# A change to a kernel

A Trainium2 kernel in raw Bass. Each change is traced through the code before it is run; then its result is given, and at the end why.

## The inputs

From the reference program:

~~~python
kernel_name = 'mk_xattn_ffn_d2_seqx_r2_1b20c8'
~~~

The reference program's inputs, by name, type and shape:

~~~text
x: float32 [8, 512, 512]
ctx_1024: float32 [8, 120, 512]
L0_xattn_Wq: float32 [512, 512]
L0_xattn_bq: float32 [512]
L0_xattn_Wk: float32 [512, 512]
L0_xattn_bk: float32 [512]
L0_xattn_Wv: float32 [512, 512]
L0_xattn_bv: float32 [512]
L0_ffn_rhs: float32 [512, 512]
L1_xattn_w_q: float32 [512, 512]
L1_xattn_w_k: float32 [512, 512]
L1_xattn_w_v: float32 [512, 512]
L1_xattn_w_o: float32 [512, 512]
L1_ffn_gate_w: float32 [9, 512]
L1_ffn_dyn_gate_w: float32 [8, 256, 512]
L1_ffn_dyn_up_w: float32 [8, 256, 512]
L1_ffn_dyn_down_w: float32 [8, 512, 256]
L1_ffn_sh_gate_w: float32 [1, 1024, 512]
L1_ffn_sh_up_w: float32 [1, 1024, 512]
L1_ffn_sh_down_w: float32 [1, 512, 1024]
~~~

## The kernel

This version passes the check below. Parts that the changes do not touch are left out, as marked.

~~~python
import concourse.bass as bass
from concourse import mybir
from contextlib import ExitStack
import math
f32 = mybir.dt.float32
f16 = mybir.dt.float16
bf16 = mybir.dt.bfloat16
u32 = mybir.dt.uint32
ALU = mybir.AluOpType
ACT = mybir.ActivationFunctionType
AX = mybir.AxisListType
P = 128
B, S, D = 8, 512, 512
J = 120
T = B * S
NT = T // P
# ... lines 17 to 19 left out
HEADS, DH = 16, 32
HC = P // DH
E = 8
IE, IS = 256, 1024
CAP = 640
# ... lines 25 to 27 left out
CT = CAP // P
# ... lines 29 to 36 left out
def need(eng, sem, n):
    if isinstance(n, int) and n <= 0:
        return
    if isinstance(sem, Again):
        sem, n = sem.handle, sem.reached + n
    eng.wait_ge(sem, n)
class Again:
    def __init__(self, handle, reached):
        self.handle, self.reached = handle, reached
# ... lines 46 to 52 left out
class Scope:
# ... lines 54 to 56 left out
    def sb(self, name, shape, dt=f32):
        return self.ctx.enter_context(self.nc.sbuf_tensor(self.stage + name, shape, dt))
    def ps(self, name, shape, dt=f32):
        return self.ctx.enter_context(self.nc.psum_tensor(self.stage + name, shape, dt))
    def sem(self, name):
        handle = self.nc.alloc_semaphore(self.stage + name)
        Scope.semaphores.append(handle)
        return handle
# ... lines 65 to 72 left out
        last = pe.matmul(out, lhs(a, k), rhs(b, k), start=n == 0, stop=n == len(terms) - 1)
# ... lines 74 to 91 left out
    def before(self, dve, u, read=None):
# ... lines 93 to 112 left out
def front(g, io, m, banks):
    LEAD, LAG = 8, 7
    NH = JB // 2
    KN, QS = HC * KC * J, HC * KC * P // 2
# ... lines 117 to 131 left out
    rsum = m.sb("rsum", [P, 4, 1])
    rinv = m.sb("rinv", [P, 4, 1])
    pT = g.late(8 * D + 2 * J, [P, 2, 2, P], f16)
    lst = m.sb("lst", [P, 4, 6])
# ... lines 136 to 140 left out
    scale = m.sb("scale", [P, 4, 1])
# ... lines 142 to 145 left out
    yq = g.late(7 * D, [P, D])
# ... lines 147 to 179 left out
    ctx_in, bias_in = [m.sem(f"ctx_in{n}") for n in range(2)], m.sem("bias_in")
# ... lines 181 to 185 left out
    b_hi, b_lo, b_prod, col_mm, col_ok, dot_ok, cb_hi, cb_lo = (
        m.sem(n) for n in ("b_hi", "b_lo", "b_prod", "col_mm", "col_ok", "dot_ok", "cb_hi", "cb_lo"))
    m_mm, m_hi, m_lo, b_mm, b_ok = (m.sem(n) for n in ("m_mm", "m_hi", "m_lo", "b_mm", "b_ok"))
    j_mm, j_f, j_hi, j_lo = (m.sem(n) for n in ("j_mm", "j_f", "j_hi", "j_lo"))
    id0, memsets, consts, rounds = m.sem("id0"), m.sem("memsets"), m.sem("consts"), m.sem("rounds")
    r_s1, r_s2, r_q, r_dg, r_mm, r_out, r_bc, r_b = (
        m.sem(n) for n in ("r_s1", "r_s2", "r_q", "r_dg", "r_mm", "r_out", "r_bc", "r_b"))
    k_out = m.sem("k_out")
    id16_ok = m.sem("id16_ok")
    zero_out = m.sem("zero_out")
# ... lines 196 to 209 left out
    def counted(kinds, n):
        return sum(kind in kinds for kind, _ in jobs[:n + 1])
# ... lines 212 to 231 left out
    def sync(sp):
        def half(n):
# ... lines 234 to 259 left out
        weight("L1_wqT")
        sp.wait_ge(memsets, 2)
        for n in range(CAP // P):
# ... lines 263 to 268 stand in the diff
            tiles(3 + n, slice(16 + 4 * n, 20 + 4 * n))
        for h in range(2):
            sp.wait_ge(j_hi, upto("k1", h))
            sp.wait_ge(j_lo, upto("k1", h))
            for b in range(TB * h, TB * h + TB):
                rows = io["k_rows"][b].rearrange("p q (k n) -> p (q k) n", k=KC)
                sp.dma_start(rows, g.k1[:, :, :, b * J:(b + 1) * J].rearrange("p q k n -> p (q k) n")).then_inc(k_out, 16)
        sp.wait_ge(k_out, 16 * B)
        packed_keys(sp, g, io, 0)
    def gpsimd(pool):
        pool.memset(g.ident[:, :], 0.0).then_inc(id0, 1)
        pool.memset(ones, 1.0).then_inc(memsets, 1)
        pool.memset(eps4[:, :], EPS).then_inc(consts, 1)
        pool.memset(half4[:, :], -0.5).then_inc(consts, 1)
        pool.memset(gain4[:, :], SC0 / WS).then_inc(consts, 1)
        pool.memset(g.half[:, :], -0.5).then_inc(consts, 1)
        pool.memset(g.eps[:, :], EPS).then_inc(consts, 1)
        pool.memset(g.one[:, :], 1.0).then_inc(consts, 1)
        pool.memset(g.ws[:, :], WS).then_inc(consts, 1)
        pool.wait_ge(id0, 1)
        pool.affine_select(out=g.ident[:, :], in_=g.ident[:, :], compare_op=ALU.not_equal, fill=1.0,
                           base=0, pattern=[[-1, P]], channel_multiplier=1).then_inc(id0, 1)
        pool.memset(yq[:, :], 0.0).then_inc(memsets, 1)
        pool.wait_ge(consts, 7)
# ... lines 293 to 301 left out
        def first_residual(u):
            if live(u):
                pool.wait_ge(a["y_ok"], u + 1)
                pool.tensor_tensor(g.x[:, u, :], g.x[:, u, :], y[:, u % 2], ALU.add).then_inc(a["x_new"], 1)
        def inverse_root(u):
            if live(u):
# ... lines 308 to 312 left out
                pool.tensor_tensor(lrstd[:, e], lve[:, e], g.half[:, 0:1], ALU.pow).then_inc(q["root"], 1)
        def row_scale(u):
            if live(u):
                e = u % 4
                pool.wait_ge(q["root"], u + 1)
                pool.wait_ge(q["scale"], u + 1)
                need(pool, q["y_ok"], u - 3)
                pool.tensor_tensor(ysc[:, e], scale[:, e], lrstd[:, e], ALU.mult).then_inc(q["ysc"], 1)
        def second_residual(u):
            if live(u):
                pool.wait_ge(q["y_ok"], u + 1)
# ... lines 324 to 333 left out
    def scalar(act):
# ... lines 335 to 371 left out
        def job_high(n):
            kind, ix = jobs[n]
            rows, cols = shape(kind)
            hi = job_parts(kind, ix)[0]
# ... lines 376 to 461 left out
    def vector(dve):
# ... lines 463 to 493 left out
        def first_keys_low(mm):
            hi, lo = m0_parts(mm, 0)
# ... lines 496 to 535 left out
        def job_low(n):
            kind, ix = jobs[n]
            rows, cols = shape(kind)
            hi, lo = job_parts(kind, ix)
# ... lines 540 to 574 left out
        def maximum(u):
            if live(u):
                dve.wait_ge(a["sim"], u + 1)
                dve.tensor_reduce(nmax[:, u % 4], sim[:, u % 2], AX.X, ALU.max, negate=True).then_inc(a["max"], 1)
# ... lines 579 to 582 left out
        def inverse_sum(u):
            if live(u):
                dve.wait_ge(a["exp"], u + 1)
                need(dve, a["y_ok"], u - 3)
                dve.reciprocal(rinv[:, u % 4], rsum[:, u % 4]).then_inc(a["sum"], 1)
        def second_statistics(u):
            if live(u):
                dve.wait_ge(a["x_new"], u + 1)
                dve.bn_stats(lst[:, u % 4], g.x[:, u, :]).then_inc(q["stats"], 1)
        def second_aggregate(u):
            if live(u):
# ... lines 594 to 596 left out
                dve.bn_aggr(lmv[:, u % 4], lst[:, u % 4]).then_inc(q["aggr"], 1)
        def largest(u):
            if live(u):
                dve.wait_ge(q["xc"], u + 1)
                dve.tensor_reduce(amax[:, u % 4], xc[:, :], AX.X, ALU.max, apply_absolute_value=True).then_inc(q["amax"], 1)
        def row_scale(u):
            if live(u):
                dve.wait_ge(q["amax"], u + 1)
                need(dve, q["ysc"], u - 3)
                dve.tensor_scalar(scale[:, u % 4], amax[:, u % 4], 1e-12 * EPS ** 0.5, -1 / 127.0, ALU.max,
                                  ALU.mult).then_inc(q["scale"], 1)
        def inverse_scale(u):
            if live(u):
                dve.wait_ge(q["scale"], u + 1)
                need(dve, q["xr"], u - 3)
                dve.reciprocal(inv[:, u % 4], scale[:, u % 4]).then_inc(q["inv"], 1)
        def rescaled(u):
            if live(u):
# ... lines 615 to 621 stand in the diff
        def step(t):
            if -8 <= t < -4:
                first_keys_low(t + 8)
# ... lines 625 to 672 left out
        dve.wait_ge(bias_in, 48)
        dve.tensor_copy(bsp[:, 0], bqk[:, :, :]).then_inc(b_hi, 1)
        dve.tensor_tensor(bprod[:, :], bqk[:, 0, :], bqk[:, 1, :], ALU.mult).then_inc(b_prod, 1)
# ... lines 676 to 691 left out
    def tensor(pe):
        for half in range(2):
# ... lines 694 to 810 left out
        def outputs(u):
            if live(u):
                b = u // TB
                if u == 0:
                    pe.wait_ge(r_b, 1)
# ... lines 816 to 821 left out
        def integers_transposed(u):
            if live(u):
# ... lines 824 to 827 left out
                if u == 0:
                    pe.wait_ge(id16_ok, 1)
# ... lines 830 to 864 left out
                keys(ring[mm][:, 0:NH], mm, 0, 1).then_inc(m_mm, 1)
            yield from step(t)
        return step_first
# ... lines 868 to 874 stand in the diff
    done.a, done.q, done.j_mm, done.j_hi, done.j_lo, done.jobs = a, q, j_mm, j_hi, j_lo, counted(REAL, NJ - 1)
    return done
def tokens(eng, g, io, b, c, done):
    for i in range(TB):
        src = io["xt_tiles"][b * TB + i, :, :].rearrange("p (a n) -> p a n", n=P)
        eng.dma_start(g.xs[:, c, :, :, i * P:(i + 1) * P].rearrange("p q k n -> p (q k) n"), src).then_inc(done, 16)
def attention1(g, io, m, banks, f):
    LEAD, LAG = 6, 5
    PLACE = (1, 0, 2, 3)
    SM = 7 * D + KC * HC * J
# ... lines 885 to 891 left out
    rsum = g.early(SM + 2 * HEADS, [P, 2, HEADS])
# ... lines 893 to 916 left out
    def sync(sp):
        sp.wait_ge(f.j_mm, f.jobs)
        sp.dma_start(gwf[:, :, :], io["gwT"].rearrange("(k p) n -> p k n", p=P)).then_inc(gw_in, 16)
        def step(t):
            if live(t) and t % TB == 3:
                b = t // TB
                if b + 1 < B:
                    need(sp, c4["s_mm"], KC * TB * b)
                    if b == 0:
                        sp.wait_ge(f.a["exp"], NT)
                        sp.wait_ge(f.q["y_ok"], NT)
# ... lines 928 to 1001 left out
    def vector(dve):
# ... lines 1003 to 1073 left out
        def logits(u):
# ... lines 1075 to 1169 left out
    def tensor(pe):
# ... lines 1171 to 1246 left out
        def product(u, half):
            if not live(u):
                return
            if half == 0:
# ... lines 1251 to 1253 left out
                if u == 0:
                    pe.wait_ge(f.q["y_ok"], NT)
# ... lines 1256 to 1302 left out
    done = State()
    done.steps = range(-LEAD, NT + LAG)
    done.engines = sync, gpsimd, scalar, vector, tensor
    done.xs_in, done.w_lo, done.rows_out, done.gt_out = xs_in, w_lo, rows_out, gt_out
    done.q_mm, done.q_lo, done.xt_mm, done.y_mm, done.of, done.g_tr, done.g_lo, done.l_mm, done.l_ok = (
# ... lines 1308 to 1313 stand in the diff
BIG = 1e30
OFF = float(1 << 20)
class Route:
    def __init__(self, sem, g):
        word = [6 * D + IS // P * D]
        def sb(shape, dt=f32):
            tile = g.land(word[0], shape, dt)
            word[0] += math.prod(shape[1:]) // (2 if dt == bf16 else 1)
            return tile
        A = lambda name: sb([P, NT, E])
        V = lambda name: sb([P, NT, 1])
# ... lines 1325 to 1336 stand in the diff
        tri = sb([P, P], bf16)
# ... lines 1338 to 1376 stand in the diff
                act.activation(ex[:, :, :], diff[:, :, :], ACT.Exp, scale=-1 / WS).then_inc(exp_out.handle, 1)
            if unit == 2 * TOPK:
                for k in range(1, TOPK):
                    need(act, exp_in, TOPK + k)
                    act.activation(pk[k - 1][:, :, :], pk[k - 1][:, :, :], ACT.Exp, scale=1 / WS).then_inc(exp_out.handle, 1)
            if unit == 2 * TOPK + 5:
# ... lines 1383 to 1389 stand in the diff
        def counted_wait(pe):
            need(pe, counted, 1)
        def pieces(dve, bank):
            chained = [0]
            def link(ins):
                chained[0] += 1
                ins.then_inc(done.handle, 1)
                need(dve, done, chained[0])
# ... lines 1398 to 1404 stand in the diff
            link(ts(rev[:, :, :], erow[:, :, :], -1.0, float(E), ALU.mult, ALU.add))
            for k in range(TOPK):
                link(reduce(thr[k][:, :, :], sm[:, :, :], AX.X, ALU.max))
                link(tt(eq[:, :, :], sm[:, :, :], wide(thr[k]), ALU.is_equal))
                link(tt(pr[:, :, :], eq[:, :, :], rev[:, :, :], ALU.mult))
                link(reduce(mx[:, :, :], pr[:, :, :], AX.X, ALU.max))
# ... lines 1411 to 1416 left out
                ts(diff[:, :, :], fac[:, :, :], 0.0, None, ALU.max).then_inc(exp_in.handle, 1)
# ... lines 1418 to 1428 left out
            for k in range(1, TOPK):
                tt(pk[k - 1][:, :, :], thr[k][:, :, :], thr[0][:, :, :], ALU.subtract).then_inc(exp_in.handle, 1)
# ... lines 1431 to 1449 left out
            dve.tensor_copy(selb[:, :, :], sel[:, :, :]).then_inc(sel_ok.handle, 1)
# ... lines 1451 to 1454 left out
            dve.tensor_copy(counts[:, :, :, :], bank).then_inc(counted.handle, 1)
# ... lines 1456 to 1470 left out
            tt(full[:, :, :], full[:, :, :], mx[:, :, 0:1].to_broadcast([P, NT, E + 1]), ALU.subtract).then_inc(exp_in.handle, 1)
            yield
            need(dve, exp_out, 2 * TOPK)
            link(reduce(z[:, :, :], full[:, :, :], AX.X, ALU.add))
            link(reduce(sd[:, :, :], full[:, :, 0:E], AX.X, ALU.add))
            link(dve.reciprocal(z[:, :, :], z[:, :, :]))
            link(ts(z[:, :, :], z[:, :, :], 1 / (WS * HS), None, ALU.mult))
            link(tt(g.gsh[:, :, :], full[:, :, E:E + 1], z[:, :, :], ALU.mult))
            link(tt(sd[:, :, :], sd[:, :, :], z[:, :, :], ALU.mult))
# ... lines 1480 to 1499 stand in the diff
    sp.dma_start(to[:, 0:KC * IE].rearrange("p (k n) -> p k n", k=KC),
                 io["dyn_gT"][e, :, :].rearrange("(k p) n -> p k n", p=P)).then_inc(done.handle, 16)
    sp.dma_start(to[:, KC * IE:2 * KC * IE].rearrange("p (k n) -> p k n", k=KC),
                 io["dyn_uT"][e, :, :].rearrange("(k p) n -> p k n", p=P)).then_inc(done.handle, 16)
    sp.dma_start(to[:, 2 * KC * IE:WN].rearrange("p (k n) -> p k n", k=IE // P),
                 io["dyn_dT"][e, :, :].rearrange("(k p) n -> p k n", p=P)).then_inc(done.handle, 16)
def gather_rows(pool, g, io, e):
    for n in range(CT):
        pool.indirect_dma_start(
            out=g.ex_rows[:, e % 2, n, :], out_offset=None, in_=io["xn_rows"],
            in_offset=bass.IndirectOffsetOnAxis(ap=g.ex_slots[:, e * CT + n, 0:1], axis=0)).then_inc(g.ex_x_in[e % 2].handle, 16)
def shared(g, io, sem, banks, f, t):
    NC = IS // P
    HS2 = S // 2
    SEVEN = 3 * NC
# ... lines 1515 to 1526 left out
    c1, u2, u3, u4 = (g.old(30 * D + n * HS2, [P, HS2]) for n in range(4))
    tok = g.old(20 * D, [P, 2, 2, 4, 2, HS2], f16)
    t_raw, t_new = g.old(16 * D, [P, 2, S]), g.old(18 * D, [P, 4, HS2])
    ps_g, ps_u, ps_y = (banks[0], banks[2]), (banks[1], banks[3]), banks[4:8]
    part = [[b[:, n * HS2:(n + 1) * HS2] for b in banks[0:4]] for n in range(2)]
    s = {n: sem() for n in ("g_mm", "u_mm", "silu", "hf", "h_hi", "h_lo", "d_mm", "y_ok", "warm", "wd_hi", "wd_lo", "kept", "w0_hi", "w0_lo",
# ... lines 1533 to 1542 stand in the diff
        if b <= SEVEN // NC:
            need(eng, s["u_mm"], NC * b)
        else:
            need(eng, s["prod"], 7 * NC * b - 7 * SEVEN)
    def sync(sp):
        def step(b):
            if 0 <= b < B - 1:
# ... lines 1550 to 1555 stand in the diff
                    cs = slice(n * NC // 2, (n + 1) * NC // 2)
                    sp.dma_start(wd_raw[:, cs], down_rows[:, cs]).then_inc(wd_in[n].handle, 16)
                return
            if b >= 1:
                for i in range(TB):
                    need(sp, s["y_ok"], TB * (b - 1) + i + 1)
                    sp.dma_start(io["out"][bass.ds(((b - 1) * TB + i) * P, P), :], res[:, i]).then_inc(out_done.handle, 16)
            if b < B:
# ... lines 1564 to 1566 left out
                need(sp, out_done, 16 * TB * b)
                sp.dma_start(res[:, :, :], io["x_rows"][b * S:(b + 1) * S, :].rearrange("(i p) n -> p i n", p=P)) \
                    .then_inc(s["back"].handle, 16)
            if b == 0:
                for c in range(NC):
# ... lines 1572 to 1577 stand in the diff
        need(sp, t.xt_mm, NT)
        step(-1)
        yield
        for b in range(B + 1):
            step(b)
            yield "rows" if b == B - 1 else None
    def gpsimd(pool):
        need(pool, t.y_mm, NT)
        need(pool, t.o_mm, KC * NT)
        need(pool, t.l_mm, NT)
        need(pool, t.g_tr, NT)
# ... lines 1589 to 1598 stand in the diff
    def scalar(act):
        need(act, t.q_mm, NT)
        need(act, t.w_lo, B)
        act.activation(sg[:, 0, 0:1], g.half[:, 0:1], ACT.Silu).then_inc(s["warm"].handle, 1)
# ... lines 1603 to 1610 left out
        for v in range(SEVEN):
# ... lines 1612 to 1614 left out
            act.activation(sg[:, c % 2], ps_g[c % 2][:, :], ACT.Silu, scale=1 / WS).then_inc(s["silu"].handle, 1)
# ... lines 1616 to 1618 left out
            if v - 1 in SUMS_AT:
                n = SUMS_AT[v - 1]
                need(act, s["sums"], 5 * n + 4)
                act.activation(sums[:, 0, :, :, n * P:(n + 1) * P], s_new[:, :, :, :], ACT.Copy, scale=WS).then_inc(s["sums_hi"].handle, 1)
# ... lines 1623 to 1625 left out
            if b == 0:
# ... lines 1627 to 1629 left out
                act.activation(wd[:, 0, c], wd_raw[:, c], ACT.Copy, scale=WS).then_inc(s["wd_hi"].handle, 1)
            if b == 1 and c == 1:
                need(act, s["d_mm"], NC)
                need(act, s["wd_lo"], NC)
                for i in range(TB):
                    act.activation(kept[:, i], ps_y[i][:, :], ACT.Copy).then_inc(s["kept"].handle, 1)
            yield
        need(act, s["sums"], 5 * NC)
        for v in range(SEVEN, B * NC):
# ... lines 1639 to 1647 left out
            if b == B - 1 and c < 3:
                need(act, g.ex_w_in[0], 48)
                act.activation(g.ex_w0[:, 0, PARTS[c]], g.ex_raw[:, 0, PARTS[c]], ACT.Copy, scale=WS).then_inc(s["w0_hi"].handle, 1)
# ... lines 1651 to 1656 left out
    def vector(dve):
        pieces = routing.pieces(dve, bank)
        tt, stt = dve.tensor_tensor, dve.scalar_tensor_tensor
# ... lines 1660 to 1667 left out
        def token_sums(b):
            d = b % 2
            chained = [14 * (b - 3)]
            def link(ins):
                chained[0] += 1
                ins.then_inc(s["tok_new"].handle, 1)
                need(dve, s["tok_new"], chained[0])
# ... lines 1675 to 1692 left out
        def weight_sums(n):
            made = 5 * n
            def link(ins):
                nonlocal made
                made += 1
                ins.then_inc(s["sums"].handle, 1)
                need(dve, s["sums"], made)
# ... lines 1700 to 1718 left out
        for v in range(SEVEN):
# ... lines 1720 to 1724 left out
            stt(hf[:, c % 2], ps_u[c % 2][:, :], HS / WS, sg[:, c % 2], ALU.mult, ALU.mult).then_inc(s["hf"].handle, 1)
            yield
            low(v)
            if b == 0:
                need(dve, s["wd_hi"], c + 1)
                stt(wd[:, 1, c], wd_raw[:, c], WS, wd[:, 0, c], ALU.mult, ALU.subtract).then_inc(s["wd_lo"].handle, 1)
            if v == 2 * NC - 1:
                need(dve, s["kept"], TB)
                need(dve, s["back"], 16)
                for i in range(TB):
                    stt(res[:, i], kept[:, i], gsh[:, i, :], res[:, i], ALU.mult, ALU.add).then_inc(s["y_ok"].handle, 1)
            if v == 2 * NC + 1:
                rows(1, range(TB))
            if v - 1 in SUMS_AT:
                next(begun)
# ... lines 1740 to 1746 stand in the diff
                    coming[0] = token_sums(b + 1)
                for n in range((2, 3, 1)[v - TOK_AT]):
                    next(coming[0])
            yield
        for v in range(SEVEN, B * NC):
# ... lines 1752 to 1756 left out
            tt(u2[:, :], part[0][1], c1[:, :], ALU.add).then_inc(s["mix"].handle, 1)
            need(dve, s["prod"], 7 * w + 3)
            need(dve, s["mix"], 7 * w + 1)
            tt(u3[:, :], part[0][2], u2[:, :], ALU.add).then_inc(s["mix"].handle, 1)
# ... lines 1761 to 1763 left out
            tt(u4[:, :], part[0][3], u2[:, :], ALU.add).then_inc(s["mix"].handle, 1)
            need(dve, s["mix"], 7 * w + 2)
            need(dve, s["hf"], v)
            tt(up[:, HS2:S], part[0][3], u3[:, :], ALU.add).then_inc(s["mix"].handle, 1)
            ahead(b, c)
            if b == B - 1 and c < 3:
                need(dve, s["w0_hi"], c + 1)
                stt(g.ex_w0[:, 1, PARTS[c]], g.ex_raw[:, 0, PARTS[c]], WS, g.ex_w0[:, 0, PARTS[c]],
# ... lines 1772 to 1777 stand in the diff
            need(dve, s["prod"], 7 * w + 6)
            tt(up[:, 0:HS2], part[1][2], u3[:, :], ALU.add).then_inc(s["mix"].handle, 1)
            need(dve, s["prod"], 7 * w + 7)
            need(dve, s["mix"], 7 * w + 3)
            tt(gate[:, HS2:S], part[1][3], u4[:, :], ALU.add).then_inc(s["mix"].handle, 1)
# ... lines 1783 to 1787 left out
            stt(hf[:, c % 2], up[:, :], HS / WS, sg[:, c % 2], ALU.mult, ALU.mult).then_inc(s["hf"].handle, 1)
# ... lines 1789 to 1794 left out
    def tensor(pe):
# ... lines 1796 to 1819 left out
        for v in range(SEVEN):
# ... lines 1821 to 1835 left out
            if v == BORROW:
                routing.counted_wait(pe)
# ... lines 1838 to 1848 left out
        for v in range(SEVEN, B * NC):
# ... lines 1850 to 1861 left out
            else:
                need(pe, s["mix"], 7 * w - 2)
            product(part[0][0], lambda a, k: g.wgu[:, k, a, cs], lambda q, k: xT[:, d, q, k, left])
            if w == 0:
                need(pe, s["hf"], v - 1)
            else:
                need(pe, s["mix"], 7 * w - 6)
            product(part[0][1], lambda a, k: sums[:, a, 1, k, cs], lambda q, k: tok[:, d, q, 1, k, :])
            if w == 0:
                need(pe, s["silu"], v)
            else:
                need(pe, s["mix"], 7 * w - 1)
            product(part[0][2], lambda a, k: sums[:, a, 2, k, cs], lambda q, k: tok[:, d, q, 2, k, :])
            if w == 0:
                need(pe, s["hf"], v)
# ... lines 1877 to 1882 stand in the diff
            need(pe, s["mix"], 7 * w + 2)
            product(part[1][2], lambda a, k: g.wgu[:, KC + 2 + k, a, cs], lambda q, k: tok[:, d, q, 3, k, :])
            need(pe, s["mix"], 7 * w + 4)
            product(part[1][3], lambda a, k: sums[:, a, 3, k, cs], lambda q, k: xT[:, d, q, 2 + k, right])
        for v in range(B * NC - 2, B * NC):
# ... lines 1888 to 1890 left out
    done = State()
    done.engines = sync, gpsimd, scalar, vector, tensor
    done.w0_hi, done.w0_lo, done.mix, done.y_ok = (s[n] for n in ("w0_hi", "w0_lo", "mix", "y_ok"))
    done.mixed = done.all_products = 7 * (B * NC - SEVEN)
    done.products = s["prod"]
    return done
def experts(g, io, sem, banks, f):
    TURNED = 2
    PARTED = slice(0, TURNED * P), slice(TURNED * P, CAP)
# ... lines 1900 to 1902 left out
    raw, xg, res, lst = g.ex_raw, g.ex_rows, g.ex_res, g.ex_slots
# ... lines 1904 to 1920 left out
    def slot(u, n):
# ... lines 1922 to 1926 left out
    def sync(sp):
        def rows_turned(u, c, n):
# ... lines 1929 to 1933 left out
            sp.dma_start_transpose(xT[:, c, :, :, n * P:(n + 1) * P].rearrange("p q k n -> p (q k) n"),
                                   halves[:, slot(u, n)].rearrange("p q n -> p (q n)")).then_inc(turned.handle, 16)
# ... lines 1936 to 1954 left out
    def gpsimd(pool):
        def step(e, d):
# ... lines 1957 to 1961 left out
            if ok(u):
                c = (d + 1) % 2
                need(pool, s["added"], 16 * CT * u)
                for n in range(CT):
                    need(pool, s["y_ok"], CT * u + n + 1)
                    pool.indirect_dma_start(
                        out=io["out"], out_offset=bass.IndirectOffsetOnAxis(ap=lst[:, u * CT + n, 0:1], axis=0),
                        in_=res[:, c, n, :], in_offset=None, compute_op=ALU.add).then_inc(s["added"].handle, 16)
# ... lines 1970 to 1976 left out
    def scalar(act):
        def silu(u, n):
# ... lines 1979 to 1982 left out
            act.activation(sg[:, n % 2, cols], ps_g[n % 2][:, cols], ACT.Silu, scale=1 / WS).then_inc(s["silu"].handle, 1)
# ... lines 1984 to 1989 left out
        def rows_high(u, c, n):
            if n >= TURNED:
                need(act, x_in[c], 16 * CT * (u // 2 + 1))
                slot_free(act, u, n)
                act.activation(halves[:, slot(u, n), 0], xg[:, c, n], ACT.Copy).then_inc(s["xt_hi"].handle, 1)
# ... lines 1995 to 1998 left out
            act.activation(xT[:, c, 0, :, n * P:(n + 1) * P], ps_x[n % 2][:, :, :], ACT.Copy).then_inc(s["xt_hi"].handle, 1)
        def output(u, c, i):
            need(act, s["y_mm"], CT * u + i + 1)
# ... lines 2002 to 2008 stand in the diff
                need(act, s["u_mm"], 4 * (u - 1))
            if n == 2:
                need(act, s["y_mm"], CT * (u - 1))
            act.activation(w[c][:, 0, PARTS[n]], raw[:, c, PARTS[n]], ACT.Copy, scale=WS).then_inc(s["w_hi"].handle, 1)
# ... lines 2013 to 2040 left out
    def vector(dve):
        def unit(u, d, n):
            v = 4 * u + n
            h, i = UNITS[n]
            cols, wide = PARTED[h], slice(0, width(h))
# ... lines 2046 to 2158 left out
def stages(nc, g, io):
    with ExitStack() as ctx:
        banks = [Scope(nc, ctx, "bank").ps(f"{n}", [P, D]) for n in range(8)]
        first = front(g, io, Scope(nc, ctx, "front"), banks)
        free = list(first.again)
        def sem():
            return Again(*free.pop())
# ... lines 2166 to 2176 stand in the diff
        def both(eng, n, join, after):
            begin = first.engines[n](eng)
            step, finish = second.engines[n](eng)
# ... lines 2180 to 2222 left out
def program(nc, io, out):
    Scope.semaphores = []
    with ExitStack() as ctx:
# ... lines 2226 to 2229 left out
        g.half = m.sb("half", [P, 1])
# ... lines 2231 to 2234 left out
        g.logits = m.sb("logits", [P, NT, E + 1])
# ... lines 2236 to 2239 left out
        half = g.wgu[:, 0:KC].rearrange("p k q n -> p (k q n)"), g.wgu[:, KC:2 * KC].rearrange("p k q n -> p (k q n)")
# ... lines 2241 to 2244 left out
        io = dict(io, out=out)
        io["xn_rows"] = nc.dram_tensor("xn_rows", [T + CAP, D], f32, kind="Internal").ap()
        io["x_rows"] = nc.dram_tensor("x_rows", [T, D], f32, kind="Internal").ap()
# ... lines 2248 to 2254 stand in the diff
            EARLY, LATE = KC * JB + KC * D, 9 * D
            land = a.sb("land", [P, 18 * D + KN + QN + EARLY + LATE])
            def view(region):
                def at(word, shape, dt=f32):
                    wide = dt in (f32, u32, mybir.dt.int32)
                    words = math.prod(shape[1:]) if wide else math.prod(shape[1:]) // 2
                    flat = region[:, word:word + words]
                    flat = flat if dt == f32 else flat.bitcast(dt)
# ... lines 2263 to 2280 left out
            g.queries = g.place[:, KN:KN + QN].bitcast(f16).rearrange("p (s r n) -> p s r n", s=2, r=HC)
            g.simb, g.rs = g.place[:, KN:KN + JB], g.place[:, 2 * D:3 * D]
            g.early, g.late = view(early), view(late)
            g.old = view(g.x[:, :, :].rearrange("p t n -> p (t n)"))
            g.ex_raw, g.ex_rows = g.land(6 * D, [P, 2, WN]), g.land(18 * D, [P, 2, CT, D])
# ... lines 2286 to 2291 stand in the diff
    import numpy as np
    c = np.ascontiguousarray
    def chunks(v):
        return c(v.reshape(KC, P).T)
# ... lines 2296 to 2315 left out
    io = {name: nc.dram_tensor("in_" + name, v.shape, mybir.dt.from_np(v.dtype), kind="ExternalInput").ap()
          for name, v in arrays.items()}
# ... lines 2318 to 2321 left out
~~~

## The check

Each version is built for the chip and then run in the instruction-level simulator with its race detector on. The run must end, and the outputs must be finite and agree with the reference within bounds. A version can fail by a data race, a semaphore race, a deadlock, NaN or inf, wrong values, a read of memory that it has not written, or a refusal by the build. The simulator fills memory that was never written with NaN and refuses most reads of bytes that still belong to an earlier tile.

## Change 1, to the kernel above

~~~diff
--- before.py
+++ after.py
@@ -263,6 +263,8 @@
             rows = slice(T + n * P, T + (n + 1) * P)
             sp.dma_start(io["xn_rows"][rows, :], yq).then_inc(zero_out, 16)
             sp.dma_start(io["out"][rows, :], yq).then_inc(zero_out, 16)
+        sp.dma_start(io["row_weights"][T * E:, :].rearrange("(p n) c -> p (n c)", p=P),
+                     yq[:, 0:CAP * E // P]).then_inc(zero_out, 16)
         for n, name in enumerate(("L1_wvT", "L1_wkT", "L1_wqT", "L1_woT")):
             sp.wait_ge(w_lo, splits_to(name))
             sp.wait_ge(w_hi, splits_to(name))
@@ -615,7 +617,7 @@
                 dve.wait_ge(q["y_mm"], u + 1)
                 dve.wait_ge(q["ysc"], u + 1)
                 if u == 0:
-                    dve.wait_ge(zero_out, 32 * (CAP // P))
+                    dve.wait_ge(zero_out, 32 * (CAP // P) + 16)
                 need(dve, q["x_new"], u)
                 dve.scalar_tensor_tensor(yq[:, :], ps_qy[:, :], ysc[:, u % 4], g.rs[:, :], ALU.mult,
                                          ALU.mult).then_inc(q["y_ok"], 1)
@@ -868,7 +870,8 @@
     done = State()
     done.steps = range(-LEAD, NT + LAG + 1)
     done.engines = sync, gpsimd, scalar, vector, tensor
-    done.again = [(x, 1) for x in (r_s2, r_bc, r_b, b_hi, b_lo, b_prod, col_mm, dot_ok, id16_ok)]
+    done.again = [(id0, 2), (consts, 7), (j_f, B), (bias_in, 48), (k_out, 16 * B), (zero_out, 16 * (2 * CT + 1))]
+    done.again += [(x, 1) for x in (r_s2, r_bc, r_b, b_hi, b_lo, b_prod, col_mm, dot_ok, id16_ok)]
     done.again += [(x, 2) for x in (r_s1, memsets, col_ok, row_sum, row_nb, b_mm, b_ok, ctx_hi, ctx_lo, rounds)]
     done.again += [(x, KC) for x in (r_q, r_dg, r_mm, r_out, cb_hi, cb_lo, row_c, wx_hi, wx_lo, g_mm, g_hi, g_lo, m_mm, m_hi, m_lo)]
     done.again += [(x, 16) for x in (*half_in, *loaded.values(), rhs_in, *ctx_in, *x_in)]
@@ -1308,6 +1311,14 @@
         s[n] for n in ("q_mm", "q_lo", "xt_mm", "y_mm", "of", "g_tr", "g_lo", "l_mm", "l_ok"))
     done.s_mm, done.exp, done.p_lo, done.o_mm = (c4[n] for n in ("s_mm", "exp", "p_lo", "o_mm"))
     return done
+LO = 32
+HI = CAP // LO
+EQ = P // LO
+WHOLE = 1.5 * 2.0 ** 23
+CONSTS = 9
+def high_of(m):
+    h, n = divmod(m, CT)
+    return n * (P // LO) + h
 TOPK = 4
 TOP_P = 0.75
 JITTER2 = 0.2
@@ -1325,12 +1336,12 @@
         sm, alive, absl, rev, eq, pr, diff, fac, ex, keep = (
             A(n) for n in ("sm", "alive", "absl", "rev", "eq", "pr", "diff", "fac", "ex", "keep"))
         oh = [A(f"oh{k}") for k in range(TOPK)]
-        rw, sel, pos, kept, wgt, slot = (A(n) for n in ("rw", "sel", "pos", "kept", "wgt", "slot"))
+        rw, sel, pos, kept, wgt = (A(n) for n in ("rw", "sel", "pos", "kept", "wgt"))
         cum0, cum1 = sm, absl
         thr = [V(f"thr{k}") for k in range(TOPK)]
         mult = [V(f"mult{k}") for k in range(TOPK)]
-        mx, athr, z, z8, csum, valid, rsum, sd, sk = (
-            V(n) for n in ("mx", "athr", "z", "z8", "csum", "valid", "rsum", "sd", "sk"))
+        mx, athr, z, z8, csum, valid, rsum, sd = (
+            V(n) for n in ("mx", "athr", "z", "z8", "csum", "valid", "rsum", "sd"))
         pk = [V(f"pk{k}") for k in range(1, TOPK)]
         full = sb([P, NT, E + 1])
         selb = sb([P, NT, E], bf16)
@@ -1338,39 +1349,86 @@
         one = sb([P, P], bf16)
         erow = sb([P, NT, E], mybir.dt.int32)
         token = sb([P, NT, 1], mybir.dt.int32)
-        blank = g.ex_slots.bitcast(mybir.dt.int32)
-        load = sb([P, NT, TOPK, 2], u32)
-        index = sb([P, NT, TOPK], u32)
+        empty = sb([P, 2, EQ, HI], mybir.dt.int32)
+        weight_at = sb([P, 2, EQ, HI], mybir.dt.int32)
+        name = sb([P, NT, 1])
+        PAIR = 2 * EQ * HI
+        absent, place, named, found = (g.land(6 * D + n * PAIR, [P, 2, EQ, HI]) for n in range(4))
+        entry = g.land(6 * D + 4 * PAIR, [P, 2 * EQ, HI, 2], u32).rearrange("p (a k) m c -> p a k m c", a=2)
+        hi, hi1, lo1 = oh[0], oh[1], oh[2]
+        row_of = g.land(6 * D, [P, NT, E * HI], f16)
+        col_of = g.land(11 * D, [P, NT, E * LO], f16)
         counts = g.land(g.ends - WN, [P, 2, NT, E])
         done = sem()
-        consts, exp_in, exp_out, sel_ok, count_mm, counted, lists = (
-            sem() for n in range(7))
-        blank_out, listed = g.soft[0], g.soft[1]
+        consts, exp_in, exp_out, sel_ok, count_mm, counted, placed, marked, list_mm, entries, weights_out, moved = (
+            sem() for n in range(12))
+        fetched = g.soft
         wide = lambda v: v[:, :, 0:1].to_broadcast([P, NT, E])
-        def constants(pool, io):
+        def constants(pool):
             pool.iota(erow[:, :, :], pattern=[[0, NT], [1, E]], base=0, channel_multiplier=0).then_inc(consts.handle, 1)
-            pool.iota(token[:, :, :], pattern=[[P, NT], [0, 1]], base=0, channel_multiplier=1).then_inc(consts.handle, 1)
-            pool.iota(blank[:, :, 0:1].rearrange("p (e n) c -> p e n c", e=E),
-                      pattern=[[0, E], [P, CAP // P], [0, 1]], base=T, channel_multiplier=1).then_inc(consts.handle, 1)
-            pool.memset(blank[:, :, 1:2], 0).then_inc(consts.handle, 1)
+            for half in range(2):
+                pool.iota(token[:, half * NT // 2:(half + 1) * NT // 2, :], pattern=[[P, NT // 2], [0, 1]],
+                          base=1 if half else -T // 2, channel_multiplier=1).then_inc(consts.handle, 1)
+                pool.iota(empty[:, half], pattern=[[-LO, EQ], [P, HI // CT], [LO * HI // CT, CT]],
+                          base=T - T // 2, channel_multiplier=1).then_inc(consts.handle, 1)
+                pool.iota(weight_at[:, half], pattern=[[1, EQ], [0, HI]], base=half * EQ + E * T // 2,
+                          channel_multiplier=0).then_inc(consts.handle, 1)
             pool.memset(one[:, :], 1.0).then_inc(consts.handle, 1)
-            need(pool, consts, 5)
+            need(pool, consts, CONSTS - 1)
             pool.affine_select(out=tri[:, :], in_=one[:, :], compare_op=ALU.is_ge, fill=0.0, base=0,
                                pattern=[[1, P]], channel_multiplier=-1).then_inc(consts.handle, 1)
-            need(pool, consts, 6)
-            pool.dma_start(io["lists"].rearrange("(n p) c -> p n c", p=P), blank[:, :, :].bitcast(u32)).then_inc(blank_out.handle, 16)
-            need(pool, blank_out, 16)
-        def scatter(pool, io):
-            need(pool, lists, 1)
-            for n in range(NT * TOPK):
-                t, k = divmod(n, TOPK)
-                need(pool, listed[n % 2], 16 * (n // 2))
+            need(pool, consts, CONSTS)
+        def marks(pool):
+            need(pool, placed, 1)
+            for m in range(HI):
+                pool.scalar_tensor_tensor(row_of.rearrange("p t (e m) -> p t e m", m=HI)[:, :, :, m], hi1[:, :, :],
+                                          float(high_of(m) + 1), name[:, :, 0:1].to_broadcast([P, NT, E]),
+                                          ALU.is_equal, ALU.mult).then_inc(marked.handle, 1)
+            for j in range(LO):
+                pool.tensor_scalar(col_of.rearrange("p t (e j) -> p t e j", j=LO)[:, :, :, j], lo1[:, :, :], float(j + 1), None,
+                                   ALU.is_equal).then_inc(marked.handle, 1)
+        def list_products(pe, out):
+            need(pe, marked, HI + LO)
+            for t in range(NT):
+                for half in range(2):
+                    last = pe.matmul(out[:, half], col_of[:, t, half * EQ * LO:(half + 1) * EQ * LO],
+                                     row_of[:, t, half * EQ * HI:(half + 1) * EQ * HI], start=t == 0, stop=t == NT - 1)
+            last.then_inc(list_mm.handle, 1)
+        def list_entries(dve, out):
+            chained = [0]
+            def link(ins):
+                chained[0] += 1
+                ins.then_inc(entries.handle, 1)
+                need(dve, entries, chained[0])
+            flat = lambda v: v[:, :, :, :].rearrange("p a k m -> p a (k m)")
+            need(dve, list_mm, 1)
+            link(dve.tensor_copy(flat(found), out))
+            link(dve.tensor_scalar(absent[:, :, :, :], found[:, :, :, :], 0.0, None, ALU.is_equal))
+            link(dve.tensor_copy(named[:, :, :, :], empty[:, :, :, :]))
+            link(dve.scalar_tensor_tensor(place[:, :, :, :], found[:, :, :, :], 0.0, found[:, :, :, :], ALU.is_gt, ALU.subtract))
+            link(dve.tensor_tensor(absent[:, :, :, :], absent[:, :, :, :], named[:, :, :, :], ALU.mult))
+            link(dve.tensor_copy(named[:, :, :, :], weight_at[:, :, :, :]))
+            link(dve.tensor_tensor(place[:, :, :, :], absent[:, :, :, :], place[:, :, :, :], ALU.subtract))
+            link(dve.tensor_scalar(entry[:, :, :, :, 0], place[:, :, :, :], float(T // 2), None, ALU.add))
+            link(dve.scalar_tensor_tensor(entry[:, :, :, :, 1], place[:, :, :, :], float(E), named[:, :, :, :], ALU.mult, ALU.add))
+        def move(sp, io):
+            need(sp, placed, 1)
+            sp.dma_start(io["row_weights"][0:T * E, :].rearrange("(t p e) c -> p t (e c)", p=P, e=E), wgt[:, :, :]) \
+                .then_inc(weights_out.handle, 16)
+            need(sp, entries, 9)
+            to = g.ex_slots.rearrange("p (a e n) c -> p a e (n c)", a=2, e=EQ)
+            for h in range(HI // CT):
+                for k in range(EQ):
+                    sp.dma_start(to[h * LO:(h + 1) * LO, :, k, :],
+                                 entry[k * LO:(k + 1) * LO, :, k, h * CT:(h + 1) * CT, :].rearrange("p a n c -> p a (n c)")) \
+                        .then_inc(moved.handle, 16)
+        def fetch_weights(pool, io):
+            need(pool, moved, self.moves)
+            need(pool, weights_out, 16)
+            for n in range(E * CT):
                 pool.indirect_dma_start(
-                    out=io["lists"], out_offset=bass.IndirectOffsetOnAxis(ap=index[:, t, k:k + 1], axis=0),
-                    in_=load[:, t, k, :], in_offset=None, bounds_check=E * CAP - 1, oob_is_err=False) \
-                    .then_inc(listed[n % 2].handle, 16)
-            for turn in listed:
-                need(pool, turn, 16 * NT * TOPK // 2)
+                    out=g.ex_weights[:, n:n + 1], out_offset=None, in_=io["row_weights"],
+                    in_offset=bass.IndirectOffsetOnAxis(ap=g.ex_slots[:, n, 1:2], axis=0)).then_inc(fetched.handle, 16)
         def exponentials(act, unit):
             if unit % 2 == 1 and unit < 2 * TOPK:
                 need(act, exp_in, unit // 2 + 1)
@@ -1383,7 +1441,7 @@
                 need(act, exp_in, 2 * TOPK)
                 act.activation(full[:, :, :], full[:, :, :], ACT.Exp, scale=1 / WS).then_inc(exp_out.handle, 1)
         def count(pe, bank):
-            need(pe, consts, 6)
+            need(pe, consts, CONSTS)
             need(pe, sel_ok, 1)
             pe.matmul(bank[:, 0], tri[:, :], selb[:, :, :], start=True, stop=True)
             pe.matmul(bank[:, 1], one[:, :], selb[:, :, :], start=True, stop=True).then_inc(count_mm.handle, 1)
@@ -1398,7 +1456,8 @@
             lg = g.logits[:, :, 0:E]
             tt, ts, stt = dve.tensor_tensor, dve.tensor_scalar, dve.scalar_tensor_tensor
             reduce = dve.tensor_reduce
-            need(dve, consts, 6)
+            need(dve, consts, CONSTS)
+            link(dve.tensor_copy(name[:, :, :], token[:, :, :]))
             link(dve.memset(alive[:, :, :], 1.0))
             link(dve.tensor_copy(sm[:, :, :], lg))
             link(stt(absl[:, :, :], lg, -1.0, lg, ALU.mult, ALU.max))
@@ -1480,20 +1539,16 @@
             link(tt(wgt[:, :, :], rw[:, :, :], wide(sd), ALU.mult))
             link(tt(wgt[:, :, :], wgt[:, :, :], kept[:, :, :], ALU.mult))
             yield
-            link(stt(slot[:, :, :], erow[:, :, :], float(CAP), pos[:, :, :], ALU.mult, ALU.add))
-            link(ts(slot[:, :, :], slot[:, :, :], -1.0 - OFF, None, ALU.add))
-            link(tt(slot[:, :, :], slot[:, :, :], kept[:, :, :], ALU.mult))
-            for k in range(TOPK):
-                yield
-                link(tt(eq[:, :, :], oh[k][:, :, :], slot[:, :, :], ALU.mult))
-                link(reduce(sk[:, :, :], eq[:, :, :], AX.X, ALU.add))
-                link(ts(index[:, :, k:k + 1], sk[:, :, :], OFF, None, ALU.add))
-                link(tt(eq[:, :, :], oh[k][:, :, :], wgt[:, :, :], ALU.mult))
-                link(reduce(load[:, :, k, 1:2].bitcast(f32), eq[:, :, :], AX.X, ALU.add))
-                link(dve.tensor_copy(load[:, :, k, 0:1], token[:, :, :]))
-            dve.tensor_copy(sk[:, :, :], sk[:, :, :]).then_inc(lists.handle, 1)
-            yield
-        self.constants, self.scatter, self.exponentials = constants, scatter, exponentials
+            link(ts(hi[:, :, :], pos[:, :, :], 1.0 / LO, -(LO + 1) / (2.0 * LO), ALU.mult, ALU.add))
+            link(ts(hi[:, :, :], hi[:, :, :], WHOLE, None, ALU.add))
+            link(ts(hi[:, :, :], hi[:, :, :], WHOLE, None, ALU.subtract))
+            link(stt(lo1[:, :, :], hi[:, :, :], -float(LO), pos[:, :, :], ALU.mult, ALU.add))
+            stt(hi1[:, :, :], hi[:, :, :], 1.0, kept[:, :, :], ALU.add, ALU.mult).then_inc(placed.handle, 1)
+            yield
+        assert word[0] <= 28 * D, word[0]
+        self.constants, self.marks, self.exponentials = constants, marks, exponentials
+        self.moved, self.moves = moved, 16 * EQ * HI // CT
+        self.list_products, self.list_entries, self.move, self.fetch_weights = list_products, list_entries, move, fetch_weights
         self.count, self.counted_wait, self.pieces = count, counted_wait, pieces
 def expert_weights(sp, g, io, e, c):
     to, done = g.ex_raw[:, c], g.ex_w_in[c]
@@ -1533,10 +1588,12 @@
                             "prod", "c1", "mix", "tok_new", "tok_hi", "sums", "sums_hi", "raw_in", "back")}
     wd_in = [sem() for n in range(2)]
     x_in = [sem() for n in range(2)]
-    out_done, slots_in = g.out_done, g.soft[2]
+    out_done = g.out_done
     routing = Route(sem, g)
     SHIFT = 1
     BORROW = NC + 4 + SHIFT
+    LISTS_AT = SEVEN + 2
+    list_bank = banks[1][:, HS2:HS2 + 2 * EQ * HI].rearrange("p (a n) -> p a n", a=2)
     bank = ps_u[SHIFT % 2][:, :].rearrange("p (a t e) -> p a t e", a=2, e=E)
     kept = wd_raw[:, 0:TB]
     def products_done(eng, b):
@@ -1550,6 +1607,8 @@
                 c = (b + 1) % 2
                 products_done(sp, b)
                 tokens(sp, g, io, b + 1, c, x_in[c].handle)
+            if b == LISTS_AT // NC + 2:
+                routing.move(sp, io)
             if b == -1:
                 down_rows = io["sh_dT"].rearrange("(c p) n -> p c n", p=P)
                 for n in range(2):
@@ -1572,6 +1631,7 @@
                     sp.dma_start(s_raw[c], io["sh_guT"][:, c * P:(c + 1) * P].rearrange("(k p) n -> p k n", p=P)) \
                         .then_inc(s["raw_in"].handle, 16)
             if b == B - 2:
+                need(sp, routing.moved, routing.moves)
                 for e in range(2):
                     expert_weights(sp, g, io, e, e)
         need(sp, t.s_mm, KC * NT)
@@ -1589,10 +1649,9 @@
         for n in range(2):
             need(pool, t.rows_out[n], 8 * NT)
             need(pool, t.gt_out[n], 8 * NT)
-        routing.constants(pool, io)
-        routing.scatter(pool, io)
-        pool.dma_start(g.ex_slots[:, :, :], io["lists"].rearrange("(n p) c -> p n c", p=P)).then_inc(slots_in.handle, 16)
-        need(pool, slots_in, 16)
+        routing.constants(pool)
+        routing.marks(pool)
+        routing.fetch_weights(pool, io)
         for e in range(2):
             gather_rows(pool, g, io, e)
         yield
@@ -1740,7 +1799,7 @@
             if v in SUMS_AT:
                 begun = weight_sums(SUMS_AT[v])
                 next(begun)
-            if SHIFT <= v < 2 * NC - 1 or v in (2 * NC, 18, 20, 22, 23):
+            if SHIFT <= v < 2 * NC - 1 or v == 2 * NC:
                 next(pieces)
             if TOK_AT <= v < TOK_AT + 3:
                 if v == TOK_AT:
@@ -1772,6 +1831,8 @@
                     ALU.mult, ALU.subtract).then_inc(s["w0_lo"].handle, 1)
             if c == 1:
                 rows(b - 1, range(2))
+            if v == LISTS_AT:
+                routing.list_entries(dve, list_bank)
             need(dve, s["prod"], 7 * w + 5)
             need(dve, s["silu"], v)
             tt(gate[:, 0:HS2], part[1][0], c1[:, :], ALU.add).then_inc(s["mix"].handle, 1)
@@ -1877,6 +1938,8 @@
             else:
                 need(pe, s["mix"], 7 * w)
             product(part[0][3], lambda a, k: sums[:, a, 0, k, cs], lambda q, k: tok[:, d, q, 0, k, :])
+            if v == LISTS_AT:
+                routing.list_products(pe, list_bank)
             down(v - 2)
             need(pe, s["c1"], w + 1)
             product(part[1][0], lambda a, k: g.wgu[:, 2 + k, a, cs], lambda q, k: xT[:, d, q, 2 + k, left])
@@ -2002,7 +2065,7 @@
             if i == 0:
                 need(act, s["added"], 16 * CT * (u - 1))
             act.activation(res[:, c, i], ps_y[i % 2][:, :], ACT.Copy,
-                           scale=lst[:, u * CT + i, 1:2].bitcast(f32)).then_inc(s["y_ok"].handle, 1)
+                           scale=g.ex_weights[:, u * CT + i:u * CT + i + 1]).then_inc(s["y_ok"].handle, 1)
         def weights_high(u, c, n):
             need(act, w_in[c], 48 * (u // 2 + 1))
             if n == 0:
@@ -2166,11 +2229,11 @@
         g.x_out = sem()
         second = attention1(g, io, Scope(nc, ctx, "attention1"), banks, first)
         spare = Scope(nc, ctx, "moe")
-        chain = spare.sem("lists_and_added")
+        chain = spare.sem("weights_and_added")
         turns = [spare.sem(f"turn{n}") for n in range(2)]
-        g.soft = Again(chain, 0), [Again(turn, 0) for turn in turns], Again(chain, 16)
-        g.ex_x_in = [Again(turn, 16 * NT * TOPK // 2) for turn in turns]
-        g.ex_added = Again(chain, 16 + 16)
+        g.soft = Again(chain, 0)
+        g.ex_x_in = [Again(turn, 0) for turn in turns]
+        g.ex_added = Again(chain, 16 * E * CT)
         g.out_done, g.ex_w_in = sem(), [sem() for n in range(2)]
         third = shared(g, io, sem, banks, first, second)
         fourth = experts(g, io, sem, banks, third)
@@ -2248,7 +2311,7 @@
         io["xt_tiles"] = nc.dram_tensor("xt_tiles", [NT, P, 2 * KC * P], f16, kind="Internal").ap()
         io["q_rows"] = nc.dram_tensor("q_rows", [NT, P, 2, KC * P], f16, kind="Internal").ap()
         io["k_rows"] = nc.dram_tensor("k_rows", [B, P, 2, KC * J], f16, kind="Internal").ap()
-        io["lists"] = nc.dram_tensor("lists", [E * CAP, 2], u32, kind="Internal").ap()
+        io["row_weights"] = nc.dram_tensor("row_weights", [(T + CAP) * E, 1], f32, kind="Internal").ap()
         with ExitStack() as actx:
             a = Scope(nc, actx, "att")
             KN, QN = HC * KC * J, HC * KC * P
@@ -2286,6 +2349,7 @@
             g.ex_res = g.old(21 * D, [P, 2, CT, D])
             g.ex_w0 = g.land(ends - WN, [P, 2, WN], f16)
             g.ex_slots = g.land(ends - WN - E * CT * 2, [P, E * CT, 2], u32)
+            g.ex_weights = g.logits.rearrange("p t e -> p (t e)")[:, 0:E * CT]
             g.gsh = g.land(ends - WN - E * CT * 2 - NT, [P, NT, 1])
             stages(nc, g, io)
 def layout(a):
~~~

### Trace

1. Hunks in order.
 - `front.sync`: one more DMA, `yq[:, 0:40]` to the tail of `row_weights`, on `zero_out`.
 - `front.vector`: the wait rises to 32*5+16 = 176.
 - `done.again`: six more semaphores for reuse.
 - Constants `LO`=32, `HI`=20, `EQ`=4 and `high_of`.
 - `Route`: tiles `empty`, `weight_at`, `name`; overlays `absent`..`entry`, `row_of`, `col_of`; functions `marks`, `list_products`, `list_entries`, `move`, `fetch_weights`; `scatter` goes.
 - `shared`: `LISTS_AT`, `list_bank` in `banks[1]`, and calls on all engines but Scalar.
 - `experts`: the scale comes from `g.ex_weights`.
 - `stages`: `chain`, `turns`, `g.soft`. `program`: `row_weights` DRAM, `ex_weights` over `g.logits`.

2. Front. `CAP*E` = 5120 rows match 128 x 40 elements of `yq`. SP waits `memsets` 2 before reading. The total on `zero_out` is 16*(2*5+1) = 176, equal to the wait and to the reuse base. The printed increments of `consts` (7) and `id0` (2) match their bases. This closes; users of `j_f` are left out.

3. Space in `Route`, in words. The start is 14D = 7168. Ten A tiles 2560, `oh` 1024, five A 1280, V tiles 128+128+256+96, `full` 288, `selb` 128, `tri` and `one` 128, `erow` 256, `token` 32, `empty` and `weight_at` 320, `name` 32: 6656 in all. The end is 13824, below 28*512 = 14336, so the assert holds.

4. Overlays. `row_of` takes 32*160/2 = 2560 words, 6D to 11D. `col_of` takes 4096 words, 11D to 19D, covering exactly the ten tiles `sm`..`keep`, which are dead once `placed` fires. `oh` begins at 19D, so `hi1` and `lo1` survive. `ex_rows` (18D to 28D) covers `wgt`, `empty` and `name`, but the gathers follow `need(pool, moved, ...)` and `need(pool, weights_out, 16)`, which come after all of their readers. Closes.

5. Waits across engines. The path is `placed` (Vector, by v = 16), `marked` 20+32 = 52 (Pool), `list_mm` (PE, v = 26), nine `entries` (Vector, v = 26), `move` on SP at b = 26//8+2 = 5, `moved` 4*4*16 = 256 = `self.moves`, then Pool. SP reaches step 5 behind products of blocks 3 and 4, which come after v = 26 without needing `moved`. No cycle.

6. Entry arithmetic. Names are -2048..-1 and 1..2048, exact in f16. A found value f < 0 gives f+2048; f > 0 gives f-1+2048. Both are the token. The second word is token*8+e. An absent slot takes `empty`, with strides `[P, HI // CT]` for h and 128 for n: row T+lo+128h+128n. At h = 3, n = 4 that is up to T+927, while `xn_rows` has T+640 rows. An empty slot with h+n >= 5 would therefore gather out of bounds. `high_of` gives h a weight of only 32 rows. Whether an expert leaves such high slots empty depends on the routing data, which is not printed: a possible fault.

7. Accumulation in `list_products`. `out[:, 0]` and `out[:, 1]` are columns 256..335 and 336..415 of `banks[1]`, one bank. The order is t=0 half 0 `start`, t=0 half 1 `start`, t=1 half 0 without start. The Trainium skill's PSUM page says a first matmul clears the written-bits of the whole 2 KiB bank in the quadrants it writes. The second start therefore clears half 0's bits, and t=1 half 0 overwrites the t=0 sum. Half 0 ends with tiles 1..31 only: tokens 0..127 vanish from the lists of experts 0..3. Half 1 keeps all 32 tiles. On a chip, the result is finite but wrong on every schedule.

8. Who else uses `banks[1]` when PE issues that loop at v = 26, w = 2? Vector reads its left half in `tt(u2[:, :], part[0][1], c1[:, :], ALU.add)`, which raises `mix` to 7*2+1 = 15. PE's last `mix` wait before the list is `need(pe, s["mix"], 7 * w)` = 14, before `part[0][3]`. Then comes `need(pe, marked, HI + LO)`, which Pool meets from work behind `placed`, at v = 16. Neither implies 15.

9. Can another wait order them? PE's wait for `c1` comes after `down(v - 2)`, after the list. `need(pe, s["mix"], 7 * w + 2)` is later still. So PE may write columns 256..415 of bank 1 while Vector reads columns 0..255 of the same bank, all four quadrants in both. The PSUM page states that a PE write and a Vector read of one bank and quadrant collide even at disjoint columns. The other second-half products are guarded this way: `c1` w+1 for bank 0, `mix` 7w+2 for bank 2, 7w+4 for bank 3. Only the new write to bank 1 lacks 7w+1. After PE sees 14, it runs one product, while Vector still has `hf` and other work before `u2`, so the overlap is realistic.

10. The later side of bank 1. Vector reads `list_bank` before `gate` raises `mix` to 19. PE at w = 3 waits 7*3-2 = 19 before its first product, and `part[0][1]` follows. Ordered.

11. `ex_weights`. The 40 fetches raise `chain` to 640, and `ex_added` starts at 640. For u = 0 and 1 `need(act, s["added"], 16 * CT * (u - 1))` has n <= 0 and returns, so Scalar waits only on `y_mm`. No printed line waits on `fetched`. The row gathers follow on Pool's queue. The DMA page has all 16 engines post a SWDGE increment, each landing after that engine's earlier writes, so full `x_in` counts would cover the fetches in hardware. A detector that orders DMAs only by waited semaphores would report a second race. This stays possible.

12. Weighing. The fault of step 7 is certain. The unordered bank 1 access of steps 8 and 9 has no wait on any printed path, and a race detector meets it during the run; step 11 adds another candidate of the same kind. The out-of-bounds row of step 6 depends on data. The forecast is a data race reported first, with wrong values as the close alternative.

Verdict before the run: it fails with a data race (chance of passing: 8 in 100).

### Result

The version was refused by the build.

~~~text
ValueError: I-2015: Engine Pool is invalid for TensorScalarPtr instruction. Must be DVE. A scalar_tensor_tensor runs only on the Vector engine (DVE), and the compiler refuses the program. Use nc.vector.scalar_tensor_tensor
  line 2276, in _: both(pool, 1, JOIN["gpsimd"], TAIL["gpsimd"])
  line 2265, in both: for tick in last:
  line 1653, in gpsimd: routing.marks(pool)
  line 1384, in marks: pool.scalar_tensor_tensor(row_of.rearrange("p t (e m) -> p t e m", m=HI)[:, :, :, m], hi1[:, :, :],
~~~

## Trying a fix

The message refuses a Pool TensorScalarPtr: line 1653 calls `routing.marks(pool)`, whose line 1384 is the added `pool.scalar_tensor_tensor`, an instruction only Vector takes. Its operation must stay (`hi1` equal to `high_of(m) + 1`, times `name`). Pool can compare with `tensor_scalar` and, after a wait on those HI comparisons, multiply all of `row_of` by `name`; `marked` then reaches HI + LO + 1. Keeping Pool avoids lengthening Vector's queue. No other printed Pool line uses this form. The refusal hides faults traced in steps 6, 7, 8 and 11. The repair gives `empty` strides LO for h and P for n, finishes each half's matmul group before the next, moves the list behind `mix` 7w+2, and makes Pool wait for all 640 `fetched` counts before the gathers.

~~~diff
--- before.py
+++ after.py
@@ -1370,5 +1370,5 @@
                 pool.iota(token[:, half * NT // 2:(half + 1) * NT // 2, :], pattern=[[P, NT // 2], [0, 1]],
                           base=1 if half else -T // 2, channel_multiplier=1).then_inc(consts.handle, 1)
-                pool.iota(empty[:, half], pattern=[[-LO, EQ], [P, HI // CT], [LO * HI // CT, CT]],
+                pool.iota(empty[:, half], pattern=[[-LO, EQ], [LO, HI // CT], [P, CT]],
                           base=T - T // 2, channel_multiplier=1).then_inc(consts.handle, 1)
                 pool.iota(weight_at[:, half], pattern=[[1, EQ], [0, HI]], base=half * EQ + E * T // 2,
@@ -1382,14 +1382,16 @@
             need(pool, placed, 1)
             for m in range(HI):
-                pool.scalar_tensor_tensor(row_of.rearrange("p t (e m) -> p t e m", m=HI)[:, :, :, m], hi1[:, :, :],
-                                          float(high_of(m) + 1), name[:, :, 0:1].to_broadcast([P, NT, E]),
-                                          ALU.is_equal, ALU.mult).then_inc(marked.handle, 1)
+                pool.tensor_scalar(row_of.rearrange("p t (e m) -> p t e m", m=HI)[:, :, :, m], hi1[:, :, :],
+                                   float(high_of(m) + 1), None, ALU.is_equal).then_inc(marked.handle, 1)
+            need(pool, marked, HI)
+            pool.tensor_tensor(row_of[:, :, :], row_of[:, :, :], name[:, :, 0:1].to_broadcast([P, NT, E * HI]),
+                               ALU.mult).then_inc(marked.handle, 1)
             for j in range(LO):
                 pool.tensor_scalar(col_of.rearrange("p t (e j) -> p t e j", j=LO)[:, :, :, j], lo1[:, :, :], float(j + 1), None,
                                    ALU.is_equal).then_inc(marked.handle, 1)
         def list_products(pe, out):
-            need(pe, marked, HI + LO)
-            for t in range(NT):
-                for half in range(2):
+            need(pe, marked, HI + LO + 1)
+            for half in range(2):
+                for t in range(NT):
                     last = pe.matmul(out[:, half], col_of[:, t, half * EQ * LO:(half + 1) * EQ * LO],
                                      row_of[:, t, half * EQ * HI:(half + 1) * EQ * HI], start=t == 0, stop=t == NT - 1)
@@ -1430,4 +1432,5 @@
                     out=g.ex_weights[:, n:n + 1], out_offset=None, in_=io["row_weights"],
                     in_offset=bass.IndirectOffsetOnAxis(ap=g.ex_slots[:, n, 1:2], axis=0)).then_inc(fetched.handle, 16)
+            need(pool, fetched, 16 * E * CT)
         def exponentials(act, unit):
             if unit % 2 == 1 and unit < 2 * TOPK:
@@ -1939,10 +1942,10 @@
                 need(pe, s["mix"], 7 * w)
             product(part[0][3], lambda a, k: sums[:, a, 0, k, cs], lambda q, k: tok[:, d, q, 0, k, :])
-            if v == LISTS_AT:
-                routing.list_products(pe, list_bank)
             down(v - 2)
             need(pe, s["c1"], w + 1)
             product(part[1][0], lambda a, k: g.wgu[:, 2 + k, a, cs], lambda q, k: xT[:, d, q, 2 + k, left])
             need(pe, s["mix"], 7 * w + 2)
+            if v == LISTS_AT:
+                routing.list_products(pe, list_bank)
             product(part[1][2], lambda a, k: g.wgu[:, KC + 2 + k, a, cs], lambda q, k: tok[:, d, q, 3, k, :])
             need(pe, s["mix"], 7 * w + 4)
~~~

Pool now issues only `tensor_scalar` and `tensor_tensor`, and the product of a 0/1 mark with a name up to 2048 is exact in f16. The moved list starts after Vector has read bank 1, and Vector raises `mix` to 7w+2 before it waits for `list_mm`, so no cycle arises. No space is added. The risks are another refusal over dtypes or pattern dimensions, and unseen users of words 6D to 19D or of the reused semaphores. Chance of passing: 62 in 100.

The patched version passed the check.

The pass confirms that Pool accepts `tensor_scalar` and `tensor_tensor` in `marks`; the patched version was not run on a chip. The patch cures the fault and gives up the fused form of the 20 calls, for 20 comparisons and one multiplication. The other four edits were not tested alone. "The refusal hides faults" overstates steps 6 and 11, which found possible ones; the `fetched` wait may not be needed. "Pool now issues only" those two holds within `marks` alone.

## Why change 1 failed

The deciding rule comes from the message: a `scalar_tensor_tensor` runs only on the Vector engine. The traceback ends at the call in `marks`, so the build stopped there and no wait or value of this version was tested by a run. Before the change nothing had to guard these lines: the removed `scatter` gave Pool only waits and indirect DMAs, and the printed calls of this form stood on the Vector engine, some through an `stt` bound to it.

On a chip. The build refuses this version, so no program exists and nothing reaches a chip.

The trace in hindsight. Step 5 went wrong: it counted "`marked` 20+32 = 52 (Pool)" and took the 20 `pool.scalar_tensor_tensor` calls as legal on Pool. No step checked which engine may issue which instruction, though `marks` is the only printed place that issues that one off the Vector engine. Noticing that would have raised the question; the rule itself is in the message. Step 12's forecast of a data race, met during the run, was therefore wrong in kind: the build refused the program before any run. Step 4 has a smaller slip: `col_of` does not cover "exactly the ten tiles". Those tiles take 14D to 19D, so it also covers words 11D to 14D, and no step asks what lay there.

The arithmetic of the other findings holds, but no run of the unpatched version reached them. The patched version has none of these three:
- Step 6: `empty` now uses `[LO, HI // CT], [P, CT]`, so the highest row is T+639 instead of T+927.
- Step 7: `for half in range(2)` is outermost, so half 0 finishes before half 1's `start` clears the bits.
- Steps 8 and 9: `list_products` now follows `need(pe, s["mix"], 7 * w + 2)`, which includes the count of 7w+1 that marks the end of Vector's read.

Step 11's candidate stays undecided. The patched version waits for `fetched` before the gathers, and no printed run shows whether the check would have objected without that wait.

To carry over. When a change moves work onto another engine's queue, check each instruction name against what that engine accepts before tracing its semaphores; here `tensor_scalar` was accepted on Pool and `scalar_tensor_tensor` was refused.
